# A change to a kernel

A Trainium2 kernel in Tile. Each change is traced through the code before it is run; then its result is given, and at the end why.

## The inputs

The reference program's inputs, by name, type and shape:

~~~text
L0_attn_x: float32 [16, 256, 128]
L0_attn_wq1: float32 [16, 128, 8]
L0_attn_wk1: float32 [16, 128, 8]
L0_attn_wq2: float32 [16, 128, 8]
L0_attn_wk2: float32 [16, 128, 8]
L0_attn_wv: float32 [16, 128, 8]
L0_attn_ln_gamma: float32 [128]
L0_attn_ln_beta: float32 [128]
L0_attn_lamb: float32 []
L0_ffn_gate_w: float32 [128, 8]
L0_ffn_gate_b: float32 [8]
L0_ffn_sw1: float32 [1, 128, 256]
L0_ffn_sb1: float32 [1, 256]
L0_ffn_sw2: float32 [1, 128, 128]
L0_ffn_sb2: float32 [1, 128]
L0_ffn_rw1: float32 [8, 128, 256]
L0_ffn_rb1: float32 [8, 256]
L0_ffn_rw2: float32 [8, 128, 128]
L0_ffn_rb2: float32 [8, 128]
L1_attn_Wq: float32 [128, 128]
L1_attn_Wk: float32 [128, 128]
L1_attn_Wv: float32 [128, 128]
L1_attn_Wo: float32 [128, 128]
L1_ffn_Wg: float32 [128, 8]
L1_ffn_bg: float32 [8]
L1_ffn_W1: float32 [8, 128, 512]
L1_ffn_b1: float32 [8, 512]
L1_ffn_W2: float32 [8, 256, 128]
L1_ffn_b2: float32 [8, 128]
~~~

## The kernel

This version passes the check below. Parts that the changes do not touch are left out, as marked.

~~~python
from contextlib import ExitStack
import concourse.bass as bass
import concourse.tile as tile
from concourse import mybir
from concourse.masks import make_identity
# ... lines 6 to 11 stand in the diff
PSUM = bass.MemoryType.PSUM
P = 128
EPS = 1e-5
MASKED = -1e30
@with_exitstack
def kernel_body(ctx: ExitStack, tc: tile.TileContext, a: dict, out: bass.AP):
    nc = tc.nc
    x_in = a["L0_attn_x"]
    B, T, C = x_in.shape
    H, _, D = a["L0_attn_wq1"].shape
    E = a["L0_ffn_gate_w"].shape[1]
    TB = 512
    NCH = TB // P
    BPB = TB // T
    NBLK = B * T // TB
    NT = T // P
    G = H // 4
    F0 = a["L0_ffn_rw2"].shape[1]
    F1 = a["L1_ffn_W2"].shape[1]
# ... lines 31 to 44 stand in the diff
        return psb.tile([P, 2, 512], FP, tag="big", name=name)
    def small(name):
        return pss.tile([P, 512], FP, tag="small", name=name)
    x_flat = x_in.flatten_outer_dims().rearrange("(n c p) d -> n p c d", c=NCH, p=P)
    out_flat = out.flatten_outer_dims().rearrange("(n c p) d -> n p c d", c=NCH, p=P)
    xs = []
    for n in range(NBLK):
        xt = xp.tile([P, NCH, C], FP, name=f"x{n}")
        nc.sync.dma_start(out=xt, in_=x_flat[n])
        xs.append(xt)
    ident = const.tile([P, P], FP, name="ident")
    make_identity(nc, ident)
    def bcast_row(src, n, name):
# ... lines 58 to 104 stand in the diff
        mv = lnp.tile([P, NCH, 2], FP, tag="mv", name=f"mv_{key}")
        for c in range(nchunk):
            nc.vector.bn_stats(st[:, c, :], src[:, c, :])
            nc.vector.bn_aggr(mv[:, c, :], st[:, c, :])
        rstd = lnp.tile([P, NCH], FP, tag="rstd", name=f"rstd_{key}")
        nc.vector.tensor_scalar(rstd[:, :nchunk], mv[:, :nchunk, 1], EPS, None, ALU.add)
        nc.gpsimd.tensor_tensor(rstd[:, :nchunk], rstd[:, :nchunk], mhalf[:, :nchunk], ALU.pow)
        for c in range(nchunk):
# ... lines 113 to 270 stand in the diff
            self.causal = layer == 1
            self.W = 2 if layer == 0 else 1
            if self.causal:
                self.by_s = [(0, 0, T), (T, P, P)]
                self.by_t = [(0, 0, P), (P, 0, T)]
                self.cols = 3 * P
            else:
# ... lines 278 to 284 stand in the diff
                for g in range(G):
                    group = {"key": f"{seq['key']}_{g}"}
                    for w in range(self.W):
                        u = {"key": f"{group['key']}_{w}", "g": g, "w": w}
                        args = (seq, group, u)
                        yield [self.maxima(*args), self.weights(*args), self.sums(*args)]
        def begin_sequence(self, seq):
            wv = wv_0 if self.layer == 0 else wv_1
            seq["x"] = self.xnT[:, seq["bb"] * T : (seq["bb"] + 1) * T]
            va = vaug[turn["v"] % NV]
            turn["v"] += 1
            pv = small(f"pv_{seq['key']}")
            for c in range(NT):
                nc.tensor.matmul(
                    pv[:, c * P : (c + 1) * P], lhsT=seq["x"][:, c * P : (c + 1) * P], rhs=wv,
                    start=True, stop=True,
                )
            nc.vector.tensor_copy(
                va[:, :, :, 0:D], pv[:, : NT * P].rearrange("p (c h d) -> p c h d", h=H, d=D)
            )
            seq["v"] = va
            seq["o"] = atp.tile([P, self.W, NT, H, D + 1], FP, tag="oall", name=f"oall_{seq['key']}")
        def begin_group(self, seq, group, g):
            wq, wk = (wq_0, wk_0) if self.layer == 0 else (wq_1, wk_1)
            q = atp.tile([P, self.W, T], FP, tag="q", bufs=3, name=f"q_{group['key']}")
            k = atp.tile([P, self.W, T], FP, tag="k", bufs=3, name=f"k_{group['key']}")
            for w in range(self.W):
                pq = small(f"pq_{group['key']}_{w}")
                nc.tensor.matmul(pq[:, 0:T], lhsT=wq[:, w, g, :], rhs=seq["x"], start=True, stop=True)
                nc.tensor.matmul(pq[:, T : 2 * T], lhsT=wk[:, w, g, :], rhs=seq["x"], start=True, stop=True)
                nc.scalar.copy(q[:, w, :], pq[:, 0:T])
                nc.scalar.activation(k[:, w, :], pq[:, T : 2 * T], AF.Identity, bias=k_ones)
            group["q"], group["k"] = q, k
        def scores(self, name, jp, stationary, moving, w, blocks, mask):
            sc = big(name)
# ... lines 320 to 324 left out
            for c, (col, first, size) in enumerate(blocks):
                for jj in range(2):
                    s = slice(32 * (2 * jp + jj), 32 * (2 * jp + jj) + 32)
                    nc.tensor.matmul(
                        sc[:, jj, col : col + size],
                        lhsT=stationary[s, w, c * P : (c + 1) * P],
                        rhs=moving[s, w, first : first + size],
# ... lines 332 to 334 left out
        def maxima(self, seq, group, u):
            if u["g"] == 0 and u["w"] == 0:
                self.begin_sequence(seq)
# ... lines 338 to 342 left out
            for jp in range(2):
# ... lines 344 to 346 left out
                if self.causal:
                    for c, (col, first, size) in enumerate(self.by_t):
                        nc.vector.tensor_reduce(
                            mp[:, c, 2 * jp : 2 * jp + 2, D : D + 1],
                            sc[:, :, col : col + size], AX.X, ALU.max, negate=True,
                        )
                else:
                    nc.vector.tensor_reduce(
                        mp[:, :, 2 * jp : 2 * jp + 2, D].rearrange("p c j -> p j c"),
                        sc.rearrange("p j (c s) -> p j c s", s=T), AX.X, ALU.max, negate=True,
                    )
                yield
        def weights(self, seq, group, u):
            q, k, w = group["q"], group["k"], u["w"]
            pm = small(f"pm_{u['key']}")
            for c in range(NT):
                nc.tensor.transpose(
                    pm[:, c * P : (c + 1) * P], u["m"][:, c].rearrange("p j s -> p (j s)"), ident
                )
            nc.vector.tensor_tensor(q[:, w, :], pm[:, :T], q[:, w, :], ALU.add)
            yield
            ex = atp.tile([P, 4, self.cols], FP, tag="ex", name=f"ex_{u['key']}")
            u["ex"] = ex
            for jp in range(2):
                sc = self.scores(f"ss_{u['key']}_{jp}", jp, k, q, w, self.by_s, masks["st"])
                nc.scalar.activation(
                    ex[:, 2 * jp : 2 * jp + 2, :], sc[:, :, : self.cols], AF.Exp, scale=ATT_SCALE
                )
                yield
        def sums(self, seq, group, u):
            g, w, W = u["g"], u["w"], self.W
            if w == 0:
                group["av"] = small(f"av_{group['key']}")
            av = group["av"]
            for c, (col, first, size) in enumerate(self.by_s):
                for j in range(4):
                    nc.tensor.matmul(
                        av[32 * j : 32 * j + 32, w * T + first : w * T + first + size],
                        lhsT=seq["v"][:, c, 4 * g + j, :],
                        rhs=u["ex"][:, j, col : col + size],
                        start=(c == 0), stop=(c == NT - 1),
                    )
            yield
# ... lines 390 to 392 left out
            nc.scalar.copy(avs, av[:, : W * T])
            yield
            po = small(f"po_{group['key']}")
            for i in range(W * NT):
                nc.tensor.transpose(po[:, i * P : (i + 1) * P], avs[:, i * P : (i + 1) * P], ident)
            nc.vector.tensor_copy(
                seq["o"][:, :, :, 4 * g : 4 * g + 4, :].rearrange("p w c j d -> p (w c) j d"),
                po[:, : W * T].rearrange("p (i j s) -> p i j s", j=4, s=32)[:, :, :, 0 : D + 1],
            )
            yield
            if g == G - 1:
# ... lines 404 to 409 stand in the diff
            rden = atp.tile([P, N, 1], FP, tag="rden", name=f"rden_{key}")
            nc.vector.reciprocal(rden, flat[:, :, D : D + 1])
            if self.layer == 0:
                nc.vector.tensor_scalar(rden[:, N // 2 :], rden[:, N // 2 :], lamb, None, ALU.mult)
            pr = atp.tile([P, N, D], FP, tag="pr", name=f"pr_{key}")
            nc.vector.tensor_tensor(pr, flat[:, :, 0:D], rden.to_broadcast([P, N, D]), ALU.mult)
            if self.layer == 0:
                o = atp.tile([P, NT, C], FP, tag="o", name=f"o_{key}")
                nc.gpsimd.tensor_tensor(
                    o.rearrange("p c d -> p (c d)"),
                    pr[:, : N // 2].rearrange("p n d -> p (n d)"),
                    pr[:, N // 2 :].rearrange("p n d -> p (n d)"), ALU.subtract,
                )
                normalized(o, NT, o, key)
                nc.gpsimd.tensor_tensor(o, o, gamma.unsqueeze(1).to_broadcast([P, NT, C]), ALU.mult)
                nc.gpsimd.tensor_tensor(o, o, beta.unsqueeze(1).to_broadcast([P, NT, C]), ALU.add)
                nc.gpsimd.tensor_tensor(xtok, xtok, o, ALU.add)
            else:
                prc = pr.rearrange("p (c h) d -> p c (h d)", c=NT)
                pt = small(f"pt_{key}")
                for c in range(NT):
                    nc.tensor.transpose(pt[:, c * P : (c + 1) * P], prc[:, c, :], ident)
                oT = atp.tile([P, T], FP, tag="oT", name=f"aoT_{key}")
                nc.scalar.copy(oT, pt[:, :T])
                py = small(f"py_{key}")
                for c in range(NT):
                    nc.tensor.matmul(
                        py[:, c * P : (c + 1) * P], lhsT=oT[:, c * P : (c + 1) * P], rhs=wo_1,
                        start=True, stop=True,
                    )
                nc.vector.tensor_tensor(
# ... lines 441 to 453 stand in the diff
        for i, raw in enumerate(srcs):
            nc.gpsimd.tensor_copy(t[:, i, :, :, 0:D], raw.rearrange("c (g j d) -> c g j d", j=4, d=D))
        return t.rearrange("c i g j s -> c i g (j s)")
    def raw_heads(name):
        return load(a[name].rearrange("h c d -> c h d"), [P, H, D], name).rearrange("c h d -> c (h d)")
    wq_0 = strips([raw_heads("L0_attn_wq1"), raw_heads("L0_attn_wq2")], "wq_0")
    wk_0 = strips([raw_heads("L0_attn_wk1"), raw_heads("L0_attn_wk2")], "wk_0")
    wv_0 = raw_heads("L0_attn_wv")
    gamma = bcast_row(a["L0_attn_ln_gamma"], C, "gamma")
    beta = bcast_row(a["L0_attn_ln_beta"], C, "beta")
    lamb = const.tile([P, 1], FP, name="lamb")
    nc.scalar.dma_start(out=lamb, in_=a["L0_attn_lamb"].partition_broadcast(P))
    keep = const.tile([P, 1], FP, name="keep")
# ... lines 467 to 481 stand in the diff
    wo_1 = load(a["L1_attn_Wo"], [P, C], "Wo")
    ones_row = const.tile([P, 4, 32], FP, name="ones_row")
    nc.gpsimd.memset(ones_row, 0.0)
    nc.gpsimd.memset(ones_row[:, :, D : D + 1], 1.0)
    one1 = const.tile([P, P], FP, name="one1")
    nc.gpsimd.memset(one1, 1.0)
    k_ones = const.tile([P, 1], FP, name="k_ones")
    ps = small("k_ones_ps")
    nc.tensor.matmul(
        ps[:, 0:1], lhsT=ones_row[0:1].rearrange("p j s -> p (j s)"), rhs=one1[0:1, 0:1],
        start=True, stop=True,
    )
    nc.vector.tensor_copy(k_ones, ps[:, 0:1])
    ident_bf = const.tile([P, P], BF, name="ident_bf")
    nc.vector.tensor_copy(ident_bf, ident)
    masks = {}
    for name, row, col in (("ts", 1, -1), ("st", -1, 1)):
        m32 = const.tile([P, 3, P], FP, tag="m32", name=f"m32_{name}")
        nc.gpsimd.memset(m32, 0.0)
        for blk in (0, 2):
            nc.gpsimd.affine_select(
                out=m32[:, blk, :], in_=m32[:, blk, :], pattern=[[col, P]], compare_op=ALU.is_ge,
                fill=MASKED, base=0, channel_multiplier=row,
            )
        m = const.tile([P, 3 * P], BF, name=f"mask_{name}")
        nc.vector.tensor_copy(m, m32.rearrange("p b t -> p (b t)"))
        masks[name] = m
    NV, NM = 2, 3
    vaug, mpad = [], []
    for i in range(NV):
        t = const.tile([P, NT, H, 32], FP, name=f"vaug{i}")
        nc.gpsimd.memset(t, 0.0)
        nc.gpsimd.memset(t[:, :, :, D : D + 1], 1.0)
        vaug.append(t)
    for i in range(NM):
# ... lines 517 to 523 stand in the diff
        if unit is not None:
            under_way.append(unit)
            stages.append(unit.pop(0))
        parts = [s for s in reversed(stages) if s is not None]
# ... lines 528 to 540 stand in the diff
    "L0_ffn_sw1", "L0_ffn_sb1", "L0_ffn_sw2", "L0_ffn_sb2", "L0_ffn_rw1", "L0_ffn_rb1",
    "L0_ffn_rw2", "L0_ffn_rb2", "L1_attn_Wq", "L1_attn_Wk", "L1_attn_Wv", "L1_attn_Wo",
    "L1_ffn_Wg", "L1_ffn_bg", "L1_ffn_W1", "L1_ffn_b1", "L1_ffn_W2", "L1_ffn_b2",
]
def kernel(**inputs):
    import numpy as _np
    import concourse.bacc as _bacc
    import concourse.tile as _tile
    from concourse import mybir as _mybir
# ... lines 550 to 552 left out
    for name in _INS:
        arr = _np.ascontiguousarray(inputs[name])
        arrays[f"in_{name}_dram"] = arr
        args[name] = nc.dram_tensor(
            f"in_{name}_dram", arr.shape, _mybir.dt.from_np(arr.dtype), kind="ExternalInput"
        ).ap()
    shape = inputs["L0_attn_x"].shape
    out = nc.dram_tensor("out_0_dram", shape, _mybir.dt.from_np(_np.dtype("float32")), kind="ExternalOutput").ap()
# ... lines 561 to 564 left out
~~~

## The check

Each version is built for the chip and then run in the instruction-level simulator with its race detector on. The run must end, and the outputs must be finite and agree with the reference within bounds. A version can fail by a data race, a semaphore race, a deadlock, NaN or inf, wrong values, a read of memory that it has not written, or a refusal by the build. The simulator fills memory that was never written with NaN and refuses most reads of bytes that still belong to an earlier tile. Tile gives a tile its slot at its first write; tiles of one tag take their slots in the order in which the code first writes them, while other ready work may be reordered; a deadlock over slots is found when the kernel is built.

## Change 1, to the kernel above

~~~diff
--- before.py
+++ after.py
@@ -6,6 +6,7 @@
 from concourse._compat import with_exitstack
 FP = mybir.dt.float32
 BF = mybir.dt.bfloat16
+I32 = mybir.dt.int32
 AF = mybir.ActivationFunctionType
 ALU = mybir.AluOpType
 AX = mybir.AxisListType
@@ -31,14 +32,21 @@
     K1 = F1 // P
     ATT_SCALE = float(D) ** -0.5
     assert C == P and H * D == P and F0 == P and T == 2 * P and 2 * T == TB
+    HB = NBLK // 2
+    HCH = HB * NCH
+    TS = 2 * P
+    NTILE = 2 * HB * TB // TS + E - 1
+    NSLOT = NTILE * TS
+    BIG = 1 << 14
+    assert NSLOT < BIG
     const = ctx.enter_context(tc.tile_pool(name="const", bufs=1))
     wp = ctx.enter_context(tc.tile_pool(name="weights", bufs=1))
     xp = ctx.enter_context(tc.tile_pool(name="x", bufs=1))
     lnp = ctx.enter_context(tc.tile_pool(name="ln", bufs=2))
-    gatep = ctx.enter_context(tc.tile_pool(name="gate", bufs=2))
+    gatep = ctx.enter_context(tc.tile_pool(name="gate", bufs=1))
     ffp = ctx.enter_context(tc.tile_pool(name="ffn", bufs=3))
     atp = ctx.enter_context(tc.tile_pool(name="attn", bufs=2))
-    dram = ctx.enter_context(tc.tile_pool(name="dram", bufs=2, space=bass.MemoryType.DRAM))
+    dram = ctx.enter_context(tc.tile_pool(name="dram", bufs=1, space=bass.MemoryType.DRAM))
     psb = ctx.enter_context(tc.tile_pool(name="psb", bufs=2, space=PSUM))
     pss = ctx.enter_context(tc.tile_pool(name="pss", bufs=4, space=PSUM))
     def big(name):
@@ -58,47 +66,105 @@
         t = const.tile([P, n], FP, name=name)
         nc.scalar.dma_start(out=t, in_=src.partition_broadcast(P))
         return t
-    gate_w0 = wp.tile([P, E], FP, name="gate_w0")
-    nc.scalar.dma_start(out=gate_w0, in_=a["L0_ffn_gate_w"])
-    gate_b0 = bcast_row(a["L0_ffn_gate_b"], E, "gate_b0")
     def load(src, shape, name):
         t = wp.tile(shape, FP, name=name)
         nc.scalar.dma_start(out=t, in_=src)
         return t
-    w1_0 = [load(a["L0_ffn_sw1"][0], [P, 2 * F0], "sw1")]
-    w2_0 = [load(a["L0_ffn_sw2"][0], [P, C], "sw2")]
-    for e in range(E):
-        w1_0.append(load(a["L0_ffn_rw1"][e], [P, 2 * F0], f"rw1_{e}"))
-        w2_0.append(load(a["L0_ffn_rw2"][e], [P, C], f"rw2_{e}"))
-    b2_0 = wp.tile([E + 1, C], FP, name="b2_0")
-    nc.scalar.dma_start(out=b2_0[0:E, :], in_=a["L0_ffn_rb2"])
-    nc.scalar.dma_start(out=b2_0[E : E + 1, :], in_=a["L0_ffn_sb2"])
-    def hidden_bias(parts, name):
-        rows = sum(p.shape[0] for p in parts)
+    gate_w = [load(a["L0_ffn_gate_w"], [P, E], "gate_w0"), load(a["L1_ffn_Wg"], [P, E], "gate_w1")]
+    gate_b = [bcast_row(a["L0_ffn_gate_b"], E, "gate_b0"), bcast_row(a["L1_ffn_bg"], E, "gate_b1")]
+    sw1 = load(a["L0_ffn_sw1"][0], [P, 2 * F0], "sw1")
+    sw2 = load(a["L0_ffn_sw2"][0], [P, C], "sw2")
+    def hidden_bias(src, rows, name):
         raw = wp.tile([rows, P], FP, name=name + "_raw")
-        r = 0
-        for p in parts:
-            nc.scalar.dma_start(out=raw[r : r + p.shape[0], :], in_=p)
-            r += p.shape[0]
+        nc.scalar.dma_start(out=raw, in_=src)
         ps = small(name + "_ps")
         nc.tensor.transpose(ps[:, :rows], raw, ident[:rows, :rows])
         t = wp.tile([P, rows], FP, name=name)
         nc.vector.tensor_copy(t, ps[:, :rows])
         return t
-    b1_0 = hidden_bias(
-        [
-            a["L0_ffn_sb1"].rearrange("e (k f) -> (e k) f", f=P),
-            a["L0_ffn_rb1"].rearrange("e (k f) -> (e k) f", f=P),
-        ],
-        "b1_0",
-    )
+    sb1 = hidden_bias(a["L0_ffn_sb1"].rearrange("e (k f) -> (e k) f", f=P), 2, "sb1")
+    sb2 = bcast_row(a["L0_ffn_sb2"][0], C, "sb2")
+    nc.vector.tensor_scalar(sb2, sb2, 0.5, None, ALU.mult)
+    W1C = [2 * F0, 2 * F1]
+    KF = [1, K1]
+    WC = [2 * F0 + C + C + 2, 2 * F1 + K1 * C + C + 2 * K1]
+    wcat = []
+    srcs = [
+        (a["L0_ffn_rw1"], a["L0_ffn_rw2"], a["L0_ffn_rb2"], a["L0_ffn_rb1"]),
+        (a["L1_ffn_W1"], a["L1_ffn_W2"], a["L1_ffn_b2"], a["L1_ffn_b1"]),
+    ]
+    def gather_weights(layer):
+        w1, w2, b2, b1 = srcs[layer]
+        wc = dram.tile([E * P, WC[layer]], FP, name=f"wcat{layer}")
+        col = W1C[layer]
+        nc.scalar.dma_start(out=wc[:, 0:col], in_=w1.rearrange("e p f -> (e p) f"))
+        v = wc.rearrange("(e p) f -> e p f", p=P)
+        for k in range(KF[layer]):
+            nc.scalar.dma_start(out=v[:, :, col : col + C], in_=w2[:, k * P : (k + 1) * P, :])
+            col += C
+        nc.scalar.dma_start(
+            out=v[:, :, col : col + C], in_=b2.unsqueeze(1).to_broadcast([E, P, C])
+        )
+        col += C
+        nk = 2 * KF[layer]
+        b1t = hidden_bias(b1.rearrange("e (k f) -> (e k) f", f=P), E * nk, f"b1_{layer}")
+        nc.scalar.dma_start(
+            out=wc[:, col : col + nk].rearrange("(e p) k -> p e k", p=P),
+            in_=b1t.rearrange("p (e k) -> p e k", k=nk),
+        )
+        wcat.append(wc)
+    gather_weights(0)
+    zero = const.tile([P, 1, C], FP, name="zero")
+    nc.gpsimd.memset(zero, 0.0)
+    slots_x, slots_y = [], []
+    for h in range(2):
+        sx = dram.tile([NSLOT, C], FP, name=f"slots_x{h}")
+        nc.scalar.dma_start(
+            out=sx.rearrange("(p i) d -> p i d", p=P),
+            in_=zero.to_broadcast([P, NSLOT // P, C]),
+        )
+        slots_x.append(sx)
+        slots_y.append(dram.tile([NSLOT, C], FP, name=f"slots_y{h}"))
     mhalf = const.tile([P, NCH], FP, name="mhalf")
     nc.gpsimd.memset(mhalf, -0.5)
+    ones = const.tile([P, P], FP, name="ones")
+    nc.gpsimd.memset(ones, 1.0)
     earlier = const.tile([P, E, E], FP, name="earlier")
     nc.gpsimd.memset(earlier, 1.0)
     nc.gpsimd.affine_select(
         out=earlier, in_=earlier, pattern=[[1, E], [-1, E]], compare_op=ALU.is_gt,
         fill=0.0, base=0, channel_multiplier=0,
+    )
+    before = const.tile([P, P], FP, name="before")
+    nc.gpsimd.memset(before, 1.0)
+    nc.gpsimd.affine_select(
+        out=before, in_=before, pattern=[[1, P]], compare_op=ALU.is_gt,
+        fill=0.0, base=0, channel_multiplier=-1,
+    )
+    same = const.tile([P, E], FP, name="same")
+    nc.vector.tensor_reduce(
+        same, ident.rearrange("p (c e) -> p e c", e=E), AX.X, ALU.add
+    )
+    sums_ce = const.tile([P, HCH * E + E], FP, name="sums_ce")
+    nc.vector.tensor_copy(
+        sums_ce[:, : HCH * E].rearrange("p (c e) -> p c e", e=E),
+        same.unsqueeze(1).to_broadcast([P, HCH, E]),
+    )
+    nc.vector.tensor_copy(sums_ce[:, HCH * E :], same)
+    nc.gpsimd.affine_select(
+        out=sums_ce[:, : HCH * E], in_=sums_ce[:, : HCH * E], pattern=[[E, HCH], [0, E]],
+        compare_op=ALU.is_gt, fill=0.0, base=0, channel_multiplier=-1,
+    )
+    NK = HB * TB // TS
+    full = const.tile([P, E, NK], FP, name="full")
+    nc.gpsimd.iota(
+        full, pattern=[[0, E], [TS, NK]], base=0, channel_multiplier=0,
+        allow_small_or_imprecise_dtypes=True,
+    )
+    number = const.tile([P, NTILE, E], FP, name="number")
+    nc.gpsimd.iota(
+        number, pattern=[[1, NTILE], [0, E]], base=0, channel_multiplier=0,
+        allow_small_or_imprecise_dtypes=True,
     )
     def normalized(src, nchunk, dst, key):
         st = lnp.tile([P, NCH, 6], FP, tag="st", name=f"st_{key}")
@@ -113,158 +179,293 @@
             nc.vector.tensor_scalar(
                 dst[:, c, :], src[:, c, :], mv[:, c, 0:1], rstd[:, c : c + 1], ALU.subtract, ALU.mult
             )
-    def normalized_T(n, key):
-        xn = lnp.tile([P, NCH, C], FP, tag="xn", name=f"xn_{key}")
+    def normalized_T(n, key, tag, bufs):
+        xn = lnp.tile([P, NCH, C], FP, tag="xn" + tag, bufs=bufs[0], name=f"xn_{key}")
         normalized(xs[n], NCH, xn, key)
         ps = small(f"xnT_ps_{key}")
         for c in range(NCH):
             nc.tensor.transpose(ps[:, c * P : (c + 1) * P], xn[:, c, :], ident)
-        xnT = lnp.tile([P, TB], FP, tag="xnT", bufs=3, name=f"xnT_{key}")
+        xnT = lnp.tile([P, TB], FP, tag="xnT" + tag, bufs=bufs[1], name=f"xnT_{key}")
         nc.scalar.copy(xnT, ps)
-        return xnT
-    def gates(xnT, gate_w, gate_b, layer, key):
-        rows = E + 1 if layer == 0 else E
-        ps = small(f"lg_ps_{key}")
-        for c in range(NCH):
-            nc.tensor.matmul(
-                ps[:, c * E : (c + 1) * E], lhsT=xnT[:, c * P : (c + 1) * P], rhs=gate_w,
-                start=True, stop=True,
-            )
-        lg = gatep.tile([P, NCH, E], FP, tag="lg", name=f"lg_{key}")
-        nc.vector.tensor_tensor(
-            lg, ps[:, : NCH * E].rearrange("p (c e) -> p c e", e=E),
-            gate_b.unsqueeze(1).to_broadcast([P, NCH, E]), ALU.add,
-        )
-        mx = gatep.tile([P, NCH, 1], FP, tag="mx", name=f"mx_{key}")
-        nc.vector.tensor_reduce(mx, lg, AX.X, ALU.max)
-        ex = gatep.tile([P, NCH, E], FP, tag="ex", name=f"ex_{key}")
-        nc.vector.tensor_tensor(ex, lg, mx.to_broadcast([P, NCH, E]), ALU.subtract)
-        nc.scalar.activation(ex, ex, AF.Exp)
-        sm = gatep.tile([P, NCH, 1], FP, tag="sm", name=f"sm_{key}")
-        nc.vector.tensor_reduce(sm, ex, AX.X, ALU.add)
-        nc.vector.reciprocal(sm, sm)
-        other = lg.unsqueeze(2).to_broadcast([P, NCH, E, E])
-        own = lg.unsqueeze(3).to_broadcast([P, NCH, E, E])
-        gt = gatep.tile([P, NCH, E, E], FP, tag="gt", name=f"gt_{key}")
-        eq = gatep.tile([P, NCH, E, E], FP, tag="eq", name=f"eq_{key}")
-        nc.vector.tensor_tensor(gt, other, own, ALU.is_gt)
-        nc.vector.tensor_tensor(eq, other, own, ALU.is_equal)
-        nc.gpsimd.tensor_tensor(
-            eq, eq, earlier.unsqueeze(1).to_broadcast([P, NCH, E, E]), ALU.mult
-        )
-        nc.vector.tensor_tensor(gt, gt, eq, ALU.add)
-        rank = gatep.tile([P, NCH, E], FP, tag="rank", name=f"rank_{key}")
-        nc.vector.tensor_reduce(rank, gt, AX.X, ALU.add)
-        nc.vector.scalar_tensor_tensor(ex, rank, 1.5, ex, ALU.is_lt, ALU.mult)
-        cw = gatep.tile([P, NCH, E + 1], FP, tag="cw", name=f"cw_{key}")
-        nc.vector.tensor_tensor(cw[:, :, 0:E], ex, sm.to_broadcast([P, NCH, E]), ALU.mult)
-        if layer == 0:
-            nc.gpsimd.memset(cw[:, :, E : E + 1], 1.0)
-        else:
-            top = gatep.tile([P, NCH, 1], FP, tag="top", name=f"top_{key}")
-            nc.vector.tensor_reduce(top, cw[:, :, 0:E], AX.X, ALU.add)
-            nc.vector.tensor_scalar(top, top, 1e-6, None, ALU.add)
-            nc.vector.reciprocal(top, top)
+        return xn, xnT
+    SYNC = mybir.DependencyInfo(mybir.DependencyClass.Sync, mybir.DependencyReason.DATA)
+    WAIT = object()
+    done_of = [0] * NBLK
+    class FFN:
+        def __init__(self, layer, which, h, last=False):
+            self.layer, self.h, self.last = layer, h, last
+            self.after = 3 * layer + 2 * which
+            self.computed = False
+            self.key = f"f{layer}{which}_{h}"
+            self.blocks = range(h * HB, (h + 1) * HB)
+            self.sx, self.sy = slots_x[h], slots_y[h]
+        def dispatch(self):
+            key, layer = self.key, self.layer
+            lg = gatep.tile([P, HCH, E], FP, tag="lg", name=f"lg_{key}")
+            self.xn, self.xnT = [], []
+            for i, n in enumerate(self.blocks):
+                while done_of[n] < self.after:
+                    yield WAIT
+                xn, xnT = normalized_T(n, f"{key}_{n}", "f", (6, 8))
+                self.xn.append(xn)
+                self.xnT.append(xnT)
+                yield
+                ps = small(f"lg_ps_{key}_{n}")
+                for c in range(NCH):
+                    nc.tensor.matmul(
+                        ps[:, c * E : (c + 1) * E], lhsT=xnT[:, c * P : (c + 1) * P],
+                        rhs=gate_w[layer], start=True, stop=True,
+                    )
+                nc.vector.tensor_tensor(
+                    lg[:, i * NCH : (i + 1) * NCH, :],
+                    ps[:, : NCH * E].rearrange("p (c e) -> p c e", e=E),
+                    gate_b[layer].unsqueeze(1).to_broadcast([P, NCH, E]), ALU.add,
+                )
+                yield
+            s3, s1 = [P, HCH, E], [P, HCH, 1]
+            def tmp(name, shape=s3, bufs=None):
+                return gatep.tile(shape, FP, tag=name, name=f"{name}_{key}", bufs=bufs)
+            s4 = [P, HCH, E, E]
+            other, own = lg.unsqueeze(2).to_broadcast(s4), lg.unsqueeze(3).to_broadcast(s4)
+            gt, eq = tmp("gt", s4, 1), tmp("eq", s4, 1)
+            nc.vector.tensor_tensor(eq, other, own, ALU.is_equal)
+            nc.gpsimd.tensor_tensor(eq, eq, earlier.unsqueeze(1).to_broadcast(s4), ALU.mult)
+            nc.vector.tensor_tensor(gt, other, own, ALU.is_gt)
+            yield
+            mx, ex = tmp("mx", s1), tmp("ex")
+            nc.vector.tensor_reduce(mx, lg, AX.X, ALU.max)
+            nc.vector.tensor_tensor(ex, lg, mx.to_broadcast(s3), ALU.subtract)
+            nc.scalar.activation(ex, ex, AF.Exp)
+            nc.vector.tensor_tensor(gt, gt, eq, ALU.add)
+            rank = tmp("rank")
+            nc.vector.tensor_reduce(rank, gt, AX.X, ALU.add)
+            taken = tmp("taken")
+            nc.vector.tensor_scalar(taken, rank, 1.5, None, ALU.is_lt)
+            yield
+            tk = taken.rearrange("p c e -> p (c e)")
+            ps = small(f"cnt_ps_{key}")
+            nc.tensor.matmul(ps[:, 0:1], lhsT=tk, rhs=ones[:, 0:1], start=True, stop=True)
+            cnt = tmp("cnt", [P, 1])
+            nc.vector.tensor_copy(cnt, ps[:, 0:1])
+            cntb = tmp("cntb", [P, P])
+            nc.vector.tensor_scalar(cntb, ones, cnt, None, ALU.mult)
+            yield
+            N = HCH * E
+            pos = small(f"pos_ps_{key}")
+            nc.tensor.matmul(pos[:, : N + E], lhsT=cntb, rhs=sums_ce, start=True, stop=False)
+            nc.tensor.matmul(pos[:, :N], lhsT=before, rhs=tk, start=False, stop=True)
+            total = tmp("total", [P, E, 1])
+            nc.vector.tensor_copy(total[:, :, 0], pos[:, N : N + E])
+            part = tmp("part", [P, E, NK])
+            nc.vector.tensor_tensor(part, total.to_broadcast([P, E, NK]), full, ALU.is_gt)
+            tiles = tmp("tiles", [P, E])
+            nc.vector.tensor_reduce(tiles, part, AX.X, ALU.add)
+            yield
+            part2 = tmp("part2", [P, E, E])
             nc.vector.tensor_tensor(
-                cw[:, :, 0:E], cw[:, :, 0:E], top.to_broadcast([P, NCH, E]), ALU.mult
-            )
-        psT = small(f"cwT_ps_{key}")
-        for c in range(NCH):
-            nc.tensor.transpose(psT[:rows, c * P : (c + 1) * P], cw[:, c, 0:rows], ident)
-        cwT = gatep.tile([E + 1, TB], FP, tag="cwT", bufs=3, name=f"cwT_{key}")
-        nc.scalar.copy(cwT[:rows], psT[:rows])
-        kept = dram.tile([E + 1, TB], FP, tag="cw", bufs=3, name=f"cwD_{key}")
-        nc.sync.dma_start(out=kept[:rows], in_=cwT[:rows])
-        return cwT, kept
-    def finish_ffn(n, acc, key):
-        oT = ffp.tile([P, TB], FP, tag="oT", bufs=2, name=f"oT_{key}")
-        nc.scalar.copy(oT, acc)
-        ps = small(f"o_ps_{key}")
-        for c in range(NCH):
-            nc.tensor.transpose(ps[:, c * P : (c + 1) * P], oT[:, c * P : (c + 1) * P], ident)
-        nc.vector.scalar_tensor_tensor(
-            xs[n].rearrange("p c d -> p (c d)"), ps, 0.5, xs[n].rearrange("p c d -> p (c d)"),
-            ALU.mult, ALU.add,
-        )
-    def glu(hidden, lhs_act, lhs_lin, xnT, func, bias_act, bias_lin, key):
-        nc.tensor.matmul(hidden[:, 0, :], lhsT=lhs_act, rhs=xnT, start=True, stop=True)
-        nc.tensor.matmul(hidden[:, 1, :], lhsT=lhs_lin, rhs=xnT, start=True, stop=True)
-        s = ffp.tile([P, TB], FP, tag="s", name=f"s_{key}")
-        nc.scalar.activation(s, hidden[:, 0, :], func, bias=bias_act)
-        h = ffp.tile([P, TB], FP, tag="h", name=f"h_{key}")
-        nc.vector.scalar_tensor_tensor(h, hidden[:, 1, :], bias_lin, s, ALU.add, ALU.mult)
-        return h
-    AHEAD = 3
-    class FFN:
-        def __init__(self, layer, which, n, last=False):
-            self.layer, self.n, self.last = layer, n, last
-            self.key = f"f{layer}{which}_{n}"
-        def prepare(self):
-            gate_w, gate_b = (gate_w0, gate_b0) if self.layer == 0 else (gate_w1, gate_b1)
-            self.rows = E + 1 if self.layer == 0 else E
-            self.xnT = normalized_T(self.n, self.key)
-            self.cwT, self.cwD = gates(self.xnT, gate_w, gate_b, self.layer, self.key)
-            self.spread = {}
-            for e in range(AHEAD):
-                self.load_spread(e)
-        def load_spread(self, e):
-            if e < E:
-                cwb = ffp.tile([P, TB], FP, tag="cwb", bufs=2 * AHEAD + 2, name=f"cwb_{self.key}_{e}")
-                nc.sync.dma_start(out=cwb, in_=self.cwD[e : e + 1, :].to_broadcast([P, TB]))
-                self.spread[e] = cwb
+                part2, earlier, tiles.unsqueeze(1).to_broadcast([P, E, E]), ALU.mult
+            )
+            first = tmp("first", [P, E])
+            nc.vector.tensor_reduce(first, part2, AX.X, ALU.add)
+            end = tmp("end", [P, E])
+            nc.vector.tensor_tensor(end, first, tiles, ALU.add)
+            nc.vector.tensor_scalar(first, first, float(TS), None, ALU.mult)
+            slot = tmp("slot")
+            nc.vector.tensor_tensor(
+                slot, pos[:, :N].rearrange("p (c e) -> p c e", e=E),
+                first.unsqueeze(1).to_broadcast(s3), ALU.add,
+            )
+            yield
+            low, high = tmp("low"), tmp("high")
+            nc.vector.scalar_tensor_tensor(low, slot, -float(BIG), taken, ALU.add, ALU.mult)
+            nc.vector.tensor_tensor(high, slot, taken, ALU.mult)
+            at = tmp("at", [P, 2, HCH])
+            nc.vector.tensor_reduce(at[:, 0, :], low, AX.X, ALU.min)
+            nc.vector.tensor_reduce(at[:, 1, :], high, AX.X, ALU.max)
+            nc.vector.tensor_tensor(
+                low, low, at[:, 0, :].unsqueeze(2).to_broadcast(s3), ALU.is_equal
+            )
+            nc.vector.tensor_tensor(
+                high, high, at[:, 1, :].unsqueeze(2).to_broadcast(s3), ALU.is_equal
+            )
+            nc.vector.tensor_scalar(at[:, 0, :], at[:, 0, :], float(BIG), None, ALU.add)
+            idx = gatep.tile([P, 2, HCH], I32, tag="idx", bufs=3, name=f"idx_{key}")
+            nc.vector.tensor_copy(idx, at)
+            self.idx = idx
+            yield
+            over = tmp("over", [P, NTILE, E])
+            nc.vector.tensor_tensor(
+                over, number, end.unsqueeze(1).to_broadcast([P, NTILE, E]), ALU.is_ge
+            )
+            expert = tmp("expert", [P, NTILE])
+            nc.vector.tensor_reduce(expert, over, AX.X, ALU.add)
+            nc.vector.tensor_scalar(expert, expert, float(E - 1), float(P), ALU.min, ALU.mult)
+            rows = gatep.tile([P, NTILE], I32, tag="rows", bufs=3, name=f"rows_{key}")
+            nc.vector.tensor_copy(rows, expert)
+            self.rows = rows
+            yield
+            sm = tmp("sm", s1)
+            nc.vector.tensor_reduce(sm, ex, AX.X, ALU.add)
+            nc.vector.reciprocal(sm, sm)
+            nc.vector.tensor_tensor(ex, ex, sm.to_broadcast(s3), ALU.mult)
+            wgt = tmp("wgt", [P, 2, HCH], 3)
+            nc.vector.tensor_tensor(low, low, ex, ALU.mult)
+            nc.vector.tensor_tensor(high, high, ex, ALU.mult)
+            nc.vector.tensor_reduce(wgt[:, 0, :], low, AX.X, ALU.add)
+            nc.vector.tensor_reduce(wgt[:, 1, :], high, AX.X, ALU.add)
+            if layer == 1:
+                top = tmp("top", [P, HCH])
+                nc.vector.tensor_tensor(top, wgt[:, 0, :], wgt[:, 1, :], ALU.add)
+                nc.vector.tensor_scalar(top, top, 1e-6, None, ALU.add)
+                nc.vector.reciprocal(top, top)
+                nc.vector.tensor_tensor(
+                    wgt, wgt, top.unsqueeze(1).to_broadcast([P, 2, HCH]), ALU.mult
+                )
+            nc.vector.tensor_scalar(wgt, wgt, 0.5, None, ALU.mult)
+            self.wgt = wgt
+            yield
+            self.scattered = []
+            for c in range(HCH):
+                for j in range(2):
+                    s = nc.gpsimd.indirect_dma_start(
+                        out=self.sx[:, :],
+                        out_offset=bass.IndirectOffsetOnAxis(ap=idx[:, j, c : c + 1], axis=0),
+                        in_=self.xn[c // NCH][:, c % NCH, :], in_offset=None,
+                    )
+                    for t in self.scattered:
+                        tc.declare_no_dep(s.ins, t.ins, reason="no slot twice")
+                    self.scattered.append(s)
+                yield
         def units(self):
             if self.layer == 0:
-                us = [(None, 0)] + [(e, 0) for e in range(E)]
-            else:
-                us = [(e, f) for e in range(E) for f in range(K1)]
-            for i, (e, f) in enumerate(us):
-                made = {}
-                yield [
-                    self.hidden(e, f, made),
-                    None,
-                    self.output(e, f, made, first=(i == 0), last=(i == len(us) - 1)),
-                ]
-        def hidden(self, e, f, made):
-            k = f"{self.key}_{e}_{f}"
-            if e is not None and f == 0:
-                self.load_spread(e + AHEAD)
-            if self.layer == 0:
-                i = 0 if e is None else e + 1
-                act, lin = slice(0, F0), slice(F0, 2 * F0)
-                w1, b1, row, func = w1_0[i], b1_0, 2 * i, AF.Silu
-                b_act, b_lin = row, row + 1
-            else:
-                act = slice((K1 + f) * P, (K1 + f + 1) * P)
-                lin = slice(f * P, (f + 1) * P)
-                w1, b1, row, func = w1_1[e], b1_1, 2 * K1 * e, AF.Gelu
-                b_act, b_lin = row + K1 + f, row + f
-            h = glu(
-                big(f"hid_{k}"), w1[:, act], w1[:, lin], self.xnT, func,
-                b1[:, b_act : b_act + 1], b1[:, b_lin : b_lin + 1], k,
-            )
-            if e is not None:
-                hw = ffp.tile([P, TB], FP, tag="hw", name=f"hw_{k}")
-                nc.gpsimd.tensor_tensor(hw, h, self.spread[e], ALU.mult)
-                h = hw
+                for i in range(HB):
+                    made = {}
+                    yield [self.shared_hidden(i, made), None, self.shared_output(i, made)]
+            self.loaded = {}
+            for j in range(NTILE):
+                u = {"j": j, "key": f"{self.key}_{j}"}
+                yield [self.begin(u), self.hidden(u), None, self.output(u)]
+        def shared_hidden(self, i, made):
+            k = f"{self.key}_s{i}"
+            hid = big(f"hid_{k}")
+            for z in range(2):
+                nc.tensor.matmul(
+                    hid[:, z, :], lhsT=sw1[:, z * F0 : (z + 1) * F0], rhs=self.xnT[i],
+                    start=True, stop=True,
+                )
+            s = ffp.tile([P, TB], FP, tag="s", name=f"s_{k}")
+            nc.scalar.activation(s, hid[:, 0, :], AF.Silu, bias=sb1[:, 0:1])
+            h = ffp.tile([P, TB], FP, tag="h", name=f"h_{k}")
+            nc.vector.scalar_tensor_tensor(h, hid[:, 1, :], sb1[:, 1:2], s, ALU.add, ALU.mult)
             made["h"] = h
             yield
-        def output(self, e, f, made, first, last):
-            if first:
-                self.acc = small(f"acc_{self.key}")
-                b2 = b2_0 if self.layer == 0 else b2_1
+        def shared_output(self, i, made):
+            ps = small(f"so_{self.key}_{i}")
+            for c in range(NCH):
                 nc.tensor.matmul(
-                    self.acc, lhsT=b2[: self.rows], rhs=self.cwT[: self.rows], start=True, stop=False
-                )
-            if self.layer == 0:
-                w2 = w2_0[0 if e is None else e + 1]
-            else:
-                w2 = w2_1[e][:, f, :]
-            nc.tensor.matmul(self.acc, lhsT=w2, rhs=made["h"], start=False, stop=last)
-            if last:
-                finish_ffn(self.n, self.acc, self.key)
+                    ps[:, c * P : (c + 1) * P], lhsT=made["h"][:, c * P : (c + 1) * P], rhs=sw2,
+                    start=True, stop=True,
+                )
+            x = xs[self.blocks[i]]
+            nc.gpsimd.tensor_tensor(x, x, sb2.unsqueeze(1).to_broadcast([P, NCH, C]), ALU.add)
+            nc.vector.scalar_tensor_tensor(
+                x.rearrange("p c d -> p (c d)"), ps, 0.5, x.rearrange("p c d -> p (c d)"),
+                ALU.mult, ALU.add,
+            )
+            yield
+        def load_tile(self, j):
+            layer, k = self.layer, f"{self.key}_{j}"
+            wt = ffp.tile([P, WC[layer]], FP, tag="wt", bufs=4, name=f"wt_{k}")
+            row = nc.sync.value_load(self.rows[0:1, j : j + 1], min_val=0, max_val=(E - 1) * P)
+            nc.sync.dma_start(out=wt, in_=wcat[layer][bass.ds(row, P), :])
+            xg = ffp.tile([P, 2, C], FP, tag="xg", bufs=4, name=f"xg_{k}")
+            ld = nc.sync.dma_start(
+                out=xg, in_=self.sx[j * TS : (j + 1) * TS, :].rearrange("(p i) d -> p i d", i=2)
+            )
+            for s in self.scattered:
+                tc.add_manual_dep(ld.ins, s.ins.name, SYNC, reason="every row may be here")
+            self.loaded[j] = wt, xg
+        def begin(self, u):
+            j = u["j"]
+            for t in range(4) if j == 0 else [j + 3]:
+                if t < NTILE:
+                    self.load_tile(t)
+            u["wt"], xg = self.loaded.pop(j)
+            ps = small(f"xT_ps_{u['key']}")
+            for i in range(2):
+                nc.tensor.transpose(ps[:, i * P : (i + 1) * P], xg[:, i, :], ident)
+            u["xT"] = ffp.tile([P, TS], FP, tag="xT", name=f"xT_{u['key']}")
+            nc.scalar.copy(u["xT"], ps[:, :TS])
+            yield
+        def hidden(self, u):
+            layer, wt, xT = self.layer, u["wt"], u["xT"]
+            K = KF[layer]
+            bias = W1C[layer] + K * C + C
+            hid = big(f"hid_{u['key']}")
+            act0, lin0, func = (0, 1, AF.Silu) if layer == 0 else (K, 0, AF.Gelu)
+            for z, base in ((0, act0), (1, lin0)):
+                for k in range(K):
+                    nc.tensor.matmul(
+                        hid[:, z, k * TS : (k + 1) * TS],
+                        lhsT=wt[:, (base + k) * P : (base + k + 1) * P], rhs=xT,
+                        start=True, stop=True,
+                    )
+            s = ffp.tile([P, K, TS], FP, tag="s", name=f"s_{u['key']}")
+            h = ffp.tile([P, K, TS], FP, tag="h", name=f"h_{u['key']}")
+            for k in range(K):
+                nc.scalar.activation(
+                    s[:, k, :], hid[:, 0, k * TS : (k + 1) * TS], func,
+                    bias=wt[:, bias + act0 + k : bias + act0 + k + 1],
+                )
+            for k in range(K):
+                nc.vector.scalar_tensor_tensor(
+                    h[:, k, :], hid[:, 1, k * TS : (k + 1) * TS],
+                    wt[:, bias + lin0 + k : bias + lin0 + k + 1], s[:, k, :], ALU.add, ALU.mult,
+                )
+            u["h"] = h
+            yield
+        def output(self, u):
+            layer, wt, j = self.layer, u["wt"], u["j"]
+            K, w2 = KF[layer], W1C[layer]
+            ps = small(f"y_ps_{u['key']}")
+            for i in range(2):
+                for k in range(K):
+                    nc.tensor.matmul(
+                        ps[:, i * P : (i + 1) * P], lhsT=u["h"][:, k, i * P : (i + 1) * P],
+                        rhs=wt[:, w2 + k * C : w2 + (k + 1) * C], start=(k == 0), stop=(k == K - 1),
+                    )
+            y = ffp.tile([P, 2, C], FP, tag="y", name=f"y_{u['key']}")
+            b2 = wt[:, w2 + K * C : w2 + (K + 1) * C].unsqueeze(1).to_broadcast([P, 2, C])
+            nc.vector.tensor_tensor(
+                y, ps[:, :TS].rearrange("p (i d) -> p i d", i=2), b2, ALU.add
+            )
+            nc.scalar.dma_start(
+                out=self.sy[j * TS : (j + 1) * TS, :].rearrange("(p i) d -> p i d", i=2), in_=y
+            )
+            self.computed = j == NTILE - 1
+            yield
+        def combine(self):
+            while not self.computed:
+                yield WAIT
+            for i, n in enumerate(self.blocks):
+                for c in range(NCH):
+                    t = i * NCH + c
+                    for j in range(2):
+                        g = ffp.tile([P, C], FP, tag="g", bufs=8, name=f"g_{self.key}_{t}_{j}")
+                        nc.gpsimd.indirect_dma_start(
+                            out=g[:, :], out_offset=None, in_=self.sy[:, :],
+                            in_offset=bass.IndirectOffsetOnAxis(
+                                ap=self.idx[:, j, t : t + 1], axis=0
+                            ),
+                        )
+                        nc.vector.scalar_tensor_tensor(
+                            xs[n][:, c, :], g, self.wgt[:, j, t : t + 1], xs[n][:, c, :],
+                            ALU.mult, ALU.add,
+                        )
+                    yield
+                done_of[n] = self.after + 1
                 if self.last:
-                    nc.sync.dma_start(out=out_flat[self.n], in_=xs[self.n])
-            yield
+                    nc.sync.dma_start(out=out_flat[n], in_=xs[n])
     class Attention:
         def __init__(self, layer, n):
             self.layer, self.n, self.key = layer, n, f"a{layer}_{n}"
@@ -278,7 +479,10 @@
                 self.by_s = self.by_t = [(0, 0, T), (T, 0, T)]
                 self.cols = 2 * T
         def prepare(self):
-            self.xnT = normalized_T(self.n, self.key)
+            while done_of[self.n] < 3 * self.layer + 1 or turn["a"] < self.layer * NBLK + self.n:
+                yield WAIT
+            _, self.xnT = normalized_T(self.n, self.key, "a", (2, 3))
+            yield
         def units(self):
             for bb in range(BPB):
                 seq = {"bb": bb, "key": f"{self.key}_{bb}"}
@@ -404,6 +608,8 @@
                 self.end_sequence(seq)
         def end_sequence(self, seq):
             key = seq["key"]
+            if seq["bb"] == BPB - 1:
+                done_of[self.n] = 3 * self.layer + 2
             xtok = xs[self.n][:, seq["bb"] * NT : (seq["bb"] + 1) * NT, :]
             N = self.W * NT * H
             flat = seq["o"].rearrange("p w c h d -> p (w c h) d")
@@ -441,13 +647,6 @@
                     xtok.rearrange("p c d -> p (c d)"), py[:, :T],
                     xtok.rearrange("p c d -> p (c d)"), ALU.add,
                 )
-    items = [FFN(0, 0, n) for n in range(NBLK)]
-    items += [Attention(0, n) for n in range(NBLK)]
-    items += [FFN(0, 1, n) for n in range(NBLK)]
-    items += [FFN(1, 0, n) for n in range(NBLK)]
-    items += [Attention(1, n) for n in range(NBLK)]
-    items += [FFN(1, 1, n, last=True) for n in range(NBLK)]
-    items[0].prepare()
     def strips(srcs, name):
         t = wp.tile([P, len(srcs), G, 4, 32], FP, name=name)
         nc.gpsimd.memset(t, 0.0)
@@ -467,15 +666,7 @@
     nc.vector.tensor_scalar(keep, lamb, -1.0, 1.0, ALU.mult, ALU.add)
     nc.vector.tensor_scalar(gamma, gamma, keep, None, ALU.mult)
     nc.vector.tensor_scalar(beta, beta, keep, None, ALU.mult)
-    gate_w1 = load(a["L1_ffn_Wg"], [P, E], "gate_w1")
-    gate_b1 = bcast_row(a["L1_ffn_bg"], E, "gate_b1")
-    w1_1 = [load(a["L1_ffn_W1"][e], [P, 2 * F1], f"W1_{e}") for e in range(E)]
-    w2_1 = [
-        load(a["L1_ffn_W2"][e].rearrange("(k f) d -> f k d", f=P), [P, K1, C], f"W2_{e}")
-        for e in range(E)
-    ]
-    b2_1 = load(a["L1_ffn_b2"], [E, C], "b2_1")
-    b1_1 = hidden_bias([a["L1_ffn_b1"].rearrange("e (k f) -> (e k) f", f=P)], "b1_1")
+    gather_weights(1)
     wq_1 = strips([load(a["L1_attn_Wq"], [P, C], "Wq")], "wq_1")
     wk_1 = strips([load(a["L1_attn_Wk"], [P, C], "Wk")], "wk_1")
     wv_1 = load(a["L1_attn_Wv"], [P, C], "Wv")
@@ -517,7 +708,7 @@
         t = const.tile([P, NT, 4, 32], FP, name=f"mpad{i}")
         nc.gpsimd.memset(t, 0.0)
         mpad.append(t)
-    turn = {"v": 0, "m": 0}
+    turn = {"v": 0, "m": 0, "a": 0}
     under_way = []
     def step(unit=None):
         stages = [u.pop(0) for u in under_way]
@@ -528,13 +719,93 @@
         while parts:
             parts = [s for s in parts if next(s, "done") != "done"]
         under_way[:] = [u for u in under_way if u]
-    for i, item in enumerate(items):
-        for j, unit in enumerate(item.units()):
+    between = []
+    def advance(n, only=None):
+        went = 0
+        for name, gen in list(between):
+            if only is not None and name != only:
+                continue
+            while went < n:
+                said = next(gen, "done")
+                if said is WAIT:
+                    break
+                if said == "done":
+                    between[:] = [b for b in between if b[0] != name]
+                    break
+                went += 1
+        return went
+    def finish(name):
+        while any(b[0] == name for b in between):
+            if advance(1, name) == 0 and any(b[0] == name for b in between):
+                if under_way:
+                    step()
+                else:
+                    assert advance(1), name
+    ffn, attn = {}, {}
+    for layer in range(2):
+        for h in range(2):
+            for which in range(2):
+                ffn[layer, which, h] = FFN(layer, which, h, last=(layer == 1 and which == 1))
+            attn[layer, h] = [Attention(layer, n) for n in range(h * HB, (h + 1) * HB)]
+    def route(layer, which, h):
+        between.append((f"D{layer}{which}{h}", ffn[layer, which, h].dispatch()))
+    def collect(layer, which, h):
+        between.append((f"K{layer}{which}{h}", ffn[layer, which, h].combine()))
+    def norms(layer, h):
+        for i, it in enumerate(attn[layer, h]):
+            between.append((f"N{layer}{h}{i}", it.prepare()))
+    def compute(layer, which, h, rate):
+        finish(f"D{layer}{which}{h}")
+        for unit in ffn[layer, which, h].units():
             step(unit)
-            if j == 2 and i + 1 < len(items):
-                items[i + 1].prepare()
+            advance(rate)
+    heads = {}
+    def attend(layer, h, first, last, rate):
+        for i in range(first, last):
+            finish(f"N{layer}{h}{i}")
+            turn["a"] += 1
+            for unit in attn[layer, h][i].units():
+                step(unit)
+                advance(rate)
+    route(0, 0, 0)
+    route(0, 0, 1)
+    collect(0, 0, 0)
+    norms(0, 0)
+    collect(0, 0, 1)
+    norms(0, 1)
+    route(0, 1, 0)
+    collect(0, 1, 0)
+    route(1, 0, 0)
+    route(0, 1, 1)
+    collect(1, 0, 0)
+    norms(1, 0)
+    collect(0, 1, 1)
+    route(1, 0, 1)
+    collect(1, 0, 1)
+    norms(1, 1)
+    route(1, 1, 0)
+    route(1, 1, 1)
+    collect(1, 1, 0)
+    collect(1, 1, 1)
+    compute(0, 0, 0, 3)
+    compute(0, 0, 1, 3)
+    attend(0, 0, 0, 4, 1)
+    attend(0, 1, 0, 2, 2)
+    compute(0, 1, 0, 2)
+    attend(0, 1, 2, 4, 2)
+    compute(1, 0, 0, 2)
+    compute(0, 1, 1, 2)
+    attend(1, 0, 0, 3, 3)
+    compute(1, 0, 1, 2)
+    attend(1, 0, 3, 4, 3)
+    attend(1, 1, 0, 4, 2)
+    compute(1, 1, 0, 3)
+    compute(1, 1, 1, 3)
     while under_way:
         step()
+        advance(2)
+    while between:
+        assert advance(1) or not between
 _INS = [
     "L0_attn_x", "L0_attn_wq1", "L0_attn_wk1", "L0_attn_wq2", "L0_attn_wk2", "L0_attn_wv",
     "L0_attn_ln_gamma", "L0_attn_ln_beta", "L0_attn_lamb", "L0_ffn_gate_w", "L0_ffn_gate_b",
~~~

### Trace

1. Hunks in order.
 - Imports: adds `I32`.
 - Sizes and pools: `HB`, `HCH`, `TS`, `NTILE`, `NSLOT`, `BIG`; `gatep` and `dram` go from bufs=2 to bufs=1.
 - Weights: resident expert weights become DRAM tables `wcat`; new DRAM tiles `slots_x`, `slots_y`.
 - Constants: `ones`, `before`, `same`, `sums_ce`, `full`, `number`.
 - `normalized_T` takes a tag suffix and bufs; FFN uses `xnf` 6 and `xnTf` 8, attention uses `xna` 2 and `xnTa` 3.
 - `FFN` is rewritten: `dispatch`, `units`, `load_tile`, `begin`, `hidden`, `output`, `combine`.
 - `Attention.prepare` becomes a generator that waits on `done_of` and `turn["a"]`; `end_sequence` sets `done_of`.
 - The driver: `between`, `advance`, `finish`, and the order of compute and attend calls.

2. Sizes. `attend(0, 0, 0, 4, 1)` indexes four items of `attn[layer, h]`, and two calls cover `attn[0, 1]` as 0..2 and 2..4, so HB = 4, NBLK = 8, HCH = 16. `cnt` is 128 rows from `lhsT=tk` of HCH*E columns, so E = 8. `NTILE` = 16 + 7 = 23 and `NSLOT` = 5888, below 16384. The worst padding is 7 extra tiles, which fits.

3. PSUM: `big` is 4 KiB times 2, `small` is 2 KiB times 4, 16 KiB together, unchanged. Do the `pos` matmuls break the accumulation bits? The first has start=True over 136 columns, the second start=False over the first 128 of them. The Trainium skill's PSUM page says that a matmul without first_mm adds where the bit is set, and the first sets it. This is sound.

4. Engine legality. GpSimd work (`eq`, `affine_select`, `iota`, the add of `sb2` into `x`) touches only SBUF tiles. PSUM reads go to Vector or Scalar. Each Vector instruction has at most one PSUM input. The [32, 128] raw bias transposes through `ident[:32, :32]`. No refusal is visible in the printed operands.

5. DRAM order. Are the scatters ordered before the gathers? `declare_no_dep` is only between scatters of the same dispatch, to distinct slots. `tc.add_manual_dep(ld.ins, s.ins.name, SYNC, ...)` ties each load to all 32 scatters. The zero fill and a previous use of `sx` are tracked accesses. This closes.

6. Uninitialised rows. Unused slots of `sx` were zeroed in full by `zero.to_broadcast([P, NSLOT // P, C])`, 46 rows per partition times 128 = 5888. Every row of `sy` is written by 23 `output` calls before `combine` starts, since it waits on `self.computed`. This closes as well.

7. Pool slots of `gatep`. `lg = gatep.tile([P, HCH, E], FP, tag="lg", ...)` gives no bufs, so `lg` has one slot; `tmp` with bufs=None gives one slot each; `gt` and `eq` say 1; only `wgt`, `idx` and `rows` have 3. `lg` is written block by block, with `yield WAIT` possible between blocks, and it is read only after all four. Question: can two dispatches have `lg` open at once?

8. First trips. `compute(0,0,0)` calls `finish("D000")`, which runs only D000 to its end. D001 follows and is finished before `compute(0,0,1)`. D010 needs `done_of` of 2, set by attention 0, and only blocks 0..3; it is finished by `compute(0, 1, 0, 2)`. These uses of `lg` follow one another, so the single slot suffices.

9. Middle trip, `compute(0, 1, 0, 2)`: 4 + 23 = 27 units, each followed by `advance(2)`. The live generators in list order are N013, K010, D100, D011, and later ones. N013 waits because `turn["a"]` is 6, below 7. K010 waits on `computed`. D100 has `after` = 3 and `done_of[0]` = 2, so it waits. D011 has `after` = 2 over blocks 4..7. Attention on blocks 4 and 5 was issued by `attend(0, 1, 0, 2, 2)`, and its last stages drain in the first steps here, so `done_of[4]` = `done_of[5]` = 2. D011 therefore normalizes block 4 already inside that call and block 5 here, writes their two parts of its `lg`, then meets `done_of[6]` = 1 and waits. The 54 available steps are ample for block 5.

10. Next, `attend(0, 1, 2, 4, 2)`. The last tile's `output` sets `computed` three steps in. K010 then takes the budget, since `went` is shared and K010 stands first; it raises `done_of[0..3]` to 3. D100 stands ahead of D011, so D100 goes on next. At the latest `compute(1, 0, 0, 2)` begins with `finish("D100")`, which advances D100 alone to its end. D011 cannot have completed before that: `done_of[7]` is set in the third stage of attention 7's last unit, two steps after the last `step(unit)` of the attend call, and `finish` steps the pipeline only if D100 waits.

11. Code order is thus: D011 writes `lg` for blocks 4 and 5; D100 writes its own `lg`, then its `eq`, `gt`, and all the rest; only later D011 writes `lg` for block 7 and reads its `lg` into `eq`, `gt`, `mx` and `ex`.

12. Can reordering rescue this? D100's first write of `lg` needs the sole slot, held by D011's `lg` until the last reader, `nc.vector.tensor_tensor(ex, lg, ...)`, of D011. That reader, like D011's `eq` and `gt`, writes a bufs=1 tag whose earlier turn is D100's, because tiles of one tag are first written in code order. D100's `eq` reads D100's `lg`. So D100's `lg` waits for D011's `eq`, which waits for D100's `eq`, which waits for D100's `lg`. The cycle holds on every schedule.

13. A second route: `xnf` has 6 buffers, two held by D011 and four by D100. D011's tile for its last block is released a slot only by D100's scatters, which need `idx`, hence D100's `lg`. The 6 buffers do cover the overlap for `xn`; the single `lg` slot does not.

14. Remaining places: weight tiles `wt` with 4 buffers are loaded at j + 3 while `begin(j)` runs, with `output` of j - 1 still later in the code. Tile j + 3 takes the slot of j - 1, whose `output` comes two steps later and depends on nothing behind that load except by queue order, which the scheduler chooses. `bufs=1` for `dram` is harmless, as every tile there has its own name.

15. Forecast: the slot cycle on `lg` in step 12 is certain and is found when the kernel is built, before any value is computed. Nothing earlier refuses the build in the printed lines.

Verdict before the run: it deadlocks (chance of passing: 6 in 100).

### Result

The version deadlocked.

~~~text
DeadlockException: Deadlock detected!
Tile lg_f10_0_1128 (needed by I-9599, InstTensorTensor from kernel.py::219) is waiting for a slot of tag 'lg' of pool 'gate' (bufs=1); all of that tag's slots are held by lg_f01_1_1129.
Tile pq_a0_6_1_3_0_9835 (needed by I-9836, InstMatmult from kernel.py::517) is waiting for a slot of tag 'small' of pool 'pss' (bufs=4); all of that tag's slots are held by lg_ps_f10_0_0_9594, lg_ps_f10_0_1_9670, lg_ps_f10_0_2_9751, lg_ps_f10_0_3_9827.
If the tiles on a line above must be live at the same time, raise bufs= for their tag or give some of them another tag.
  line 832, in kernel: with _tile.TileContext(nc) as tc:
~~~

## Trying a fix

Steps 9 to 12 found it. `lg_f10_0` waits for the one slot of tag `lg`, held by the half-written `lg_f01_1`. The four `lg_ps_f10_0_*` tiles wait for `lg_f10_0`, so `pq_a0_6_1_3_0` starves. The repair supplies a second `lg` slot.

~~~diff
--- before.py
+++ after.py
@@ -202,5 +202,5 @@
         def dispatch(self):
             key, layer = self.key, self.layer
-            lg = gatep.tile([P, HCH, E], FP, tag="lg", name=f"lg_{key}")
+            lg = gatep.tile([P, HCH, E], FP, tag="lg", bufs=2, name=f"lg_{key}")
             self.xn, self.xnT = [], []
             for i, n in enumerate(self.blocks):
~~~

`lg_f10_0` gets its own slot, so D100 can finish and free `eq`, `gt` and `ex` for D011. Two slots cover the overlap, since D101 is written after both, and the cost is 512 bytes per partition. The six `xnf` buffers are then exactly full with two blocks of D011 and four of D100, but the scatters of D100 free them. The main risk is a fault later in the build or run that the deadlock hid. Chance of passing: 82 in 100.

The patched version passed the check.

The run confirms that a second `lg` slot is enough: the single-slot temporaries and the six `xnf` buffers pass as they stand. The patched version was not run on a chip. The patch cures the fault and gives up no overlap, only 512 bytes per partition. It rests on the printed order of `compute` and `attend` calls; another order, with more dispatches open at once, was not tested.

## Why change 1 failed

The stated Tile rule decides the case, that tiles of one tag are first written in code order, together with the release: a slot is freed only after its tile's last use, which for `lg` is a read. Before the change, `gates` wrote and read `lg` in one call without a pause, in a pool with `bufs=2`, so no other `lg` could come between. The yields between blocks let another dispatch come between, and `gatep` went from `bufs=2` to `bufs=1`, so `lg`, which names no bufs of its own, had one slot for two open tiles.

On a chip. The build stops while the instructions are being ordered, so no program exists and nothing reaches a chip.

The trace in hindsight. Steps 7 to 12 decided it. Step 13, "D011's tile for its last block", is incomplete: after two tiles of D011 and four of D100 the 6 `xnf` slots are full, so blocks 6 and 7 both wait for a slot; the passing run shows that they get one. Step 4, "The [32, 128] raw bias", is wrong for layer 0, which has E * 2 = 16 rows, and for `sb1`, which has 2; 32 in layer 1 needs K1 = 2. The trace did not follow the `small` tiles. The message shows that they close a second circle: `lg_f01_1` still needs block 6, block 6 needs attention 6, and attention 6 waits for a `small` slot held by tiles that wait for `lg_f10_0`. The `wt` doubt of step 14 is settled by the patched version, which has the same lines and runs.

To carry over. When work becomes generators that pause between a tile's first write and its last read, write out the code order in which two of them interleave, and check for every tag they share, the PSUM tags that feed them included, that its slots cover the tiles open at once, or that a tile which waits for a slot does not hold up the release of that slot.
